# A change to a kernel

A Trainium2 kernel in raw Bass. Each change is traced through the code before it is run; then its result is given, and at the end why.

## The inputs

From the reference program:

~~~python
kernel_name = 'mk_prb_d1_jaxref_r8_52eec8'
~~~

The reference program's inputs, by name, type and shape:

~~~text
L0_attn_x: float32 [8, 1024, 128]
L0_attn_W_qkv: float32 [128, 384]
L0_attn_W_o: float32 [128, 128]
L0_ffn_centroids: float32 [8, 128]
L0_ffn_ln_g: float32 [8, 128]
L0_ffn_ln_b: float32 [8, 128]
L0_ffn_w1: float32 [8, 512, 128]
L0_ffn_b1: float32 [8, 512]
L0_ffn_w2: float32 [8, 128, 512]
L0_ffn_b2: float32 [8, 128]
~~~

## The kernel

This version passes the check below. Parts that the changes do not touch are left out, as marked.

~~~python
import concourse.bass as bass
from concourse import mybir
from contextlib import ExitStack
F32, BF16 = mybir.dt.float32, mybir.dt.bfloat16
I32, U32 = mybir.dt.int32, mybir.dt.uint32
ALU = mybir.AluOpType
ACT = mybir.ActivationFunctionType
AX = mybir.AxisListType.X
def reach(eng, sem, value):
    if value > 0:
        eng.wait_ge(sem, value)
def moe_attention_kernel(nc, x, w_qkv, w_o, centroids, ln_g, ln_b, w1, b1, w2, b2, out):
    B, L, D = x.shape
    E, F, _ = w1.shape
    P = 128
    H = 16
    DK = D // H
    NCH = L // P
    NT = B * NCH
    NTOK = B * L
    HALF = B // 2
    NQ = NT // HALF
    G = 4
    J = H // G
    FC = F // P
# ... lines 26 to 31 left out
    BATCH = G * HALF
# ... lines 33 to 42 left out
    STEPS = [(0, 0, B // 2), (0, B // 2, B)] + [(c, 0, B) for c in range(1, NCH)]
    RAW = 3
    x_v = x.rearrange("b (c p) d -> p c b d", p=P)
    slots_d = nc.dram_tensor("slots_d", ((E * RT + 1) * P, ROW), F32, kind="Internal").ap()
# ... lines 47 to 52 stand in the diff
            return ctx.enter_context(nc.sbuf_tensor(name, shape, dt))
        def sem(name):
            return ctx.enter_context(nc.semaphore(name))
        S = {}
        def s(name):
            if name not in S:
                S[name] = sem(name)
            return S[name]
# ... lines 61 to 63 left out
        WE = F + FC * D
        tokens = sb("tokens", [P, 3 * WE])
        xin = tokens[:, 0:2 * B * D].rearrange("p (a b d) -> p a b d", a=2, b=B)
        ws = tokens[:, :].rearrange("p (a w) -> p a w", a=3)
# ... lines 68 to 73 stand in the diff
        causal = sb("causal", [P, CH])
        headmask = sb("headmask", [P, P])
        gmask = sb("gmask", [P, J * DK])
        eps = sb("eps", [P, 1])
        junk = sb("junk", [P, 1])
# ... lines 79 to 89 stand in the diff
        rstd = sb("rstd", [P, NT])
        nmr = sb("nmr", [P, NT])
# ... lines 92 to 100 left out
        vz = sb("vz", [P, 2, NC, HALF, G, PAIRS, J * DK])
        TW = NC * PAIRS * CH
        pr = sb("pr", [P, 2, G, PAIR * TW])
# ... lines 104 to 106 left out
        state = sb("state", [P, B, GW])
        smid = sb("smid", [P, HALF, GW])
# ... lines 109 to 116 stand in the diff
        rank = sb("rank", [P, BATCH, E])
        scan = sb("scan", [P, 2, BATCH, E], BF16)
# ... lines 119 to 130 left out
        before = sb("before", [P, E, E])
        ahead = sb("ahead", [P, E, E])
# ... lines 133 to 139 stand in the diff
        top = sb("top", [P, NT])
        pos_i = sb("pos_i", [P, NT], I32)
# ... lines 142 to 147 left out
        xsT = wide[:, 2 * D:4 * D].rearrange("p (a d) -> p a d", a=2)
        assert NS * E >= 4 * D
        room = qx[:, :, :, :, :].rearrange("p a i j t -> p (a i j t)")
        ht = room[:, 0:2 * F].rearrange("p (a f) -> p a f", a=2)
        ye = room[:, 2 * F:2 * F + DEEP * D].rearrange("p (k d) -> p k d", d=D)
        yb = room[:, 2 * F + DEEP * D:2 * F + DEEP * D + 2 * D].rearrange("p (a d) -> p a d", a=2)
        BANK = 512
        sc = ctx.enter_context(nc.psum_tensor("sc", [P, G * BANK], F32))
        SC = [sc[:, g * BANK:(g + 1) * BANK] for g in range(G)]
        banks = [ctx.enter_context(nc.psum_tensor(f"bank{i}", [P, BANK], F32)) for i in range(4)]
        FA, FB, Y = banks[0], banks[1], banks[2:4]
        RANK = HALF * GW
        def own_columns(up, par, c):
            v = vz[CH * up:CH * (up + 1), par, c, 0, 0, 0, 2 * DK * up:2 * DK * up + DK]
            return bass.AP(tensor=vz, offset=v.offset,
                           ap=[[2 * NC * HALF * G * PAIRS * SW, CH], [PAIRS * SW, HALF * G], [SW + DK, PAIRS], [1, DK]])
# ... lines 164 to 167 left out
        def inner(k):
            return SC[2 + k % 2] if k else FA
# ... lines 170 to 178 left out
        def _(sp):
            def load_tokens(c):
                if c == 2:
                    sp.wait_ge(s("lnx_act"), 2)
                if c > 2:
                    sp.wait_ge(s("lnx_act"), c)
                    sp.wait_ge(s("lnx_pool"), 2 * (c - 2))
                if c >= 2:
                    sp.wait_ge(s("lnx_dve"), c)
                sp.dma_start(xin[:, c % 2, :, :], x_v[:, c, :, :]).then_inc(s(f"x_in{c + 1}"), 16)
            def load_resid(n):
                half = n % 2
                reach(sp, s(f"attn_out{half}"), 16 * (n // 2))
# ... lines 192 to 204 stand in the diff
                sp.wait_ge(s("tail_ready"), 1)
                regs = [sp.alloc_register(f"tail{e}") for e in range(E)]
                sp.load(regs, tail_i[0:1, 0:E])
                for e in range(E):
                    row = sp.snap(regs[e], min_val=0, max_val=((E - 1) * RT + RT - 1) * P)
                    sp.dma_start(slots_d[bass.ds(row, P), :], empty[:, :]).then_inc(s("tails"), 16)
# ... lines 211 to 217 stand in the diff
            load_tokens(1)
            sp.dma_start(wo[:, :], w_o).then_inc(s("wo_in"), 16)
# ... lines 220 to 222 left out
            def store_quad(n):
                c, half = n // 2, n % 2
                sp.wait_ge(s("res_ready"), n + 1)
                sp.dma_start(out_v[:, c, half * HALF:(half + 1) * HALF, :], res[:, half, :, :])\
                  .then_inc(s(f"attn_out{half}"), 16)
            for n in range(NQ - 1):
                if n + 3 < NCH:
                    load_tokens(n + 3)
# ... lines 231 to 238 stand in the diff
                    load_expert(n - 3)
                if n >= 9 and n - 9 + RAW < E:
                    load_expert(n - 9 + RAW)
                if n == LATE + 1:
                    fill_tails()
            tiles = [sp.alloc_register(f"tile{j}") for j in range(RING)]
            def load_slots(i):
                last = min(RING, NS - RING * i)
                sp.load(tiles[0:last], place_i[0:1, RING * i:RING * i + last])
                for j in range(last):
                    k = RING * i + j
                    a = k % DEEP
                    tile = sp.snap(tiles[j], min_val=0, max_val=E * RT)
                    reach(sp, s(f"out_done{a}"), 16 * (k // DEEP))
                    sp.dma_start(xs[:, a, :], slots_v[:, bass.ds(tile, 1), :]).then_inc(s(f"se_in{a}"), 16)
            sp.wait_ge(s("eid_ready"), 1)
            sp.wait_ge(s("tails"), 16 * (E + 1))
            for a in range(2):
                sp.wait_ge(s(f"scattered{a}"), 16 * NT // 2)
            load_slots(0)
            store_quad(NQ - 2)
            store_quad(NQ - 1)
            for i in range(1, ROUNDS):
                load_slots(i)
            for a in range(DEEP):
                sp.wait_ge(s(f"out_done{a}"), 16 * ((NS - a + DEEP - 1) // DEEP))
        @block.gpsimd
        def _(pool):
            pool.memset(ident[:, :], 0.0).then_inc(s("pool_c"), 1)
# ... lines 268 to 272 left out
            pool.affine_select(out=ident[:, :], in_=ident[:, :], compare_op=ALU.not_equal, fill=1.0, base=0,
# ... lines 274 to 306 left out
            def values_own(n):
                pool.wait_ge(s("v_sb"), n + 1)
# ... lines 309 to 317 left out
            def mask_scores(h):
                pool.wait_ge(s("se_sb"), h + 1)
                pv = pr[:, h % 2, 0, :].rearrange("p (j t) -> p j t", t=CH)
                pool.tensor_tensor(pv, pv, bcast(causal[:, :], 1, PAIR * TW // CH), ALU.mult).then_inc(s("pr_even"), 1)
            def send_rows(count):
                for t in range(sent[0], min(NT, sent[0] + count)):
                    if t % BATCH == 0:
                        pool.wait_ge(s("route_done"), t // BATCH + 1)
                        pool.wait_ge(s("rows_done"), t // BATCH + 1)
                    pool.indirect_dma_start(slots_d, bass.IndirectOffsetOnAxis(ap=pos_i[:, t:t + 1], axis=0),
                                            rows[:, t, :], None, bounds_check=E * RT * P - 1, oob_is_err=False)\
                        .then_inc(s(f"scattered{t % 2}"), 16)
                    sent[0] = t + 1
            def state_middle(n):
                half = n % 2
                pool.wait_ge(s("dsta_sb"), n + 1)
                reach(pool, s("inter_ps"), n)
                if n < 2:
                    pool.tensor_copy(smid[:, :, :], dstate[:, 0, :, :]).then_inc(s("smid_ready"), 1)
                else:
                    pool.tensor_tensor(smid[:, :, :], state[:, half * HALF:(half + 1) * HALF, :], dstate[:, 0, :, :],
                                       ALU.add).then_inc(s("smid_ready"), 1)
            def state_end(n):
# ... lines 341 to 344 left out
                pool.tensor_tensor(state[:, half * HALF:(half + 1) * HALF, :], smid[:, :, :], dstate[:, 1, :, :],
                                   ALU.add).then_inc(s("state_ready"), 1)
            values_own(0)
            for h in range(ROUTED):
                n = h // 2
                mask_scores(h)
                if h % 2 == 0:
                    state_middle(n)
                    state_end(n)
                    if n > 3:
                        send_rows(1)
                    if n + 1 < NCH:
                        ln_norm(n + 2, range(4))
                        ln_norm(n + 2, (4,))
                    else:
                        pool.wait_ge(s("q_ps"), n + 2)
                        send_rows(1)
                else:
                    if n + 1 >= NCH:
                        send_rows(1)
                    if n + 1 < LATE:
                        values_own(n + 1)
                    if n >= 3:
                        send_rows(2)
            for h in range(ROUTED, NH):
                n = h // 2
                pool.wait_ge(s("sc_ps"), h + 1)
                send_rows(1)
                if h % 2 == 0:
                    pool.wait_ge(s("av_ps"), h)
                    send_rows(1)
                    if n + 1 < NQ:
                        pool.wait_ge(s("q_ps"), n + 2)
                        send_rows(1)
# ... lines 379 to 387 stand in the diff
                pool.wait_ge(s(f"attn_out{half}"), 16 * NCH)
            def scatter_out(k):
                a = k % DEEP
                pool.wait_ge(s("ye_ready"), k + 1)
                pool.indirect_dma_start(out_rows,
                                        bass.IndirectOffsetOnAxis(ap=xs[:, a, D + 2:D + 3].bitcast(U32), axis=0),
                                        ye[:, a, :], None, bounds_check=NTOK - 1, oob_is_err=False,
                                        compute_op=ALU.add).then_inc(s(f"out_done{a}"), 16)
# ... lines 396 to 398 left out
        def _(act):
            def ln_root(st):
# ... lines 401 to 404 left out
                nc.scalar.activation(std[:, c % 2, lo:hi], mv[:, c * B + lo:c * B + hi, 1], ACT.Sqrt, bias=eps[:, 0:1])\
                    .then_inc(s("std_ready"), 1)
            def ln_norm(st, tiles):
                c = STEPS[st][0]
                act.wait_ge(s("nmr_ready"), st + 1)
                for b in tiles:
                    t = c * B + b
                    last = nc.scalar.activation(rows[:, t, 0:D], xin[:, c % 2, b, :], ACT.Identity, bias=nmr[:, t:t + 1],
                                                scale=rstd[:, t:t + 1])
                last.then_inc(s("lnx_act"), 1)
            def xT_copy(u, bank):
                act.wait_ge(s("xT_ps"), u + 1)
                nc.scalar.activation(xT[:, HALF * u:HALF * (u + 1), :],
                                     bank[:, :].rearrange("p (i t) -> p i t", t=P), ACT.Copy).then_inc(s("xT_sb"), 1)
            def affT_copy(b):
                act.wait_ge(s("affT_ps"), b + 1)
                reach(act, s("aff_ps"), b)
                nc.scalar.activation(affT[:, :], Y[0][:, :], ACT.Copy).then_inc(s("affT_sb"), 1)
            def q_expand(n, j):
# ... lines 424 to 426 left out
                ins = nc.scalar.activation(qx[:, n % 2, :, j, :], FA[:, :].rearrange("p (i t) -> p i t", t=P), ACT.Copy,
                                           scale=gmask[:, j * DK:j * DK + 1])
                if j == J - 1:
                    ins.then_inc(s("qx_sb"), 1)
            def q_copy(n):
                reach(act, s("inter_ps"), n - 1)
                nc.scalar.activation(qT[:, n % 2, :], FA[:, :], ACT.Copy).then_inc(s("qT_sb"), 1)
# ... lines 434 to 437 left out
            def k_root(n):
                act.wait_ge(s("kvar_ready"), n + 1)
                reach(act, s("krs_ready"), n)
                nc.scalar.activation(kstd[:, :], kvar[:, :], ACT.Sqrt, scale=1.0 / DK, bias=eps[:, 0:1])\
                    .then_inc(s("kstd_ready"), 1)
            def second_root(b):
                act.wait_ge(s("var2_ready"), b + 1)
                tiles = slice(b * BATCH, (b + 1) * BATCH)
                nc.scalar.activation(tmp_nt2[:, tiles], tmp_nt[:, tiles], ACT.Sqrt, bias=eps[:, 0:1])\
                    .then_inc(s("std2_ready"), 1)
            def score_copy(h):
                act.wait_ge(s("sc_ps"), h + 1)
                reach(act, s("av_ps"), h - 1)
                nc.scalar.activation(pr[:, h % 2, 0, :], SC[0], ACT.Copy).then_inc(s("se_sb"), 1)
            def values_own(n):
                act.wait_ge(s("v_sb"), n + 1)
                reach(act, s("av_ps"), 2 * (n - 1))
                nc.scalar.activation(own_columns(0, n % 2, 0), values_of(0, 0), ACT.Copy)
                nc.scalar.activation(own_columns(1, n % 2, 1), values_of(1, 1), ACT.Copy).then_inc(s("vz_own"), 1)
            def values_across(n):
                act.wait_ge(s("v_sb"), n + 1)
# ... lines 459 to 461 left out
                nc.scalar.activation(own_columns(0, n % 2, 1), values_of(0, 1), ACT.Copy)
                nc.scalar.activation(own_columns(1, n % 2, 0), values_of(1, 0), ACT.Copy).then_inc(s("vz_across"), 1)
            def small_copy():
                act.wait_ge(s("small_ps"), 1)
                nc.scalar.activation(smallT[:, 0:NSM], Y[1][:, 0:NSM], ACT.Copy).then_inc(s("small_sb"), 1)
            def kT_copy(n):
                act.wait_ge(s("kT_ps"), n + 1)
                reach(act, s("sc_ps"), 2 * (n - 1))
                nc.scalar.activation(kT[:, n % 2, :], FB[:, :], ACT.Copy).then_inc(s("kT_sb"), 1)
            def kn_copy(n):
                act.wait_ge(s("kn_ps"), n + 1)
                reach(act, s("ds_ps"), n - 1)
                nc.scalar.activation(kn[:, n % 2, :], FB[:, :], ACT.Copy).then_inc(s("kn_sb"), 1)
            def y_copy(n):
# ... lines 476 to 489 stand in the diff
            ln_norm(0, (0, 1))
            ln_root(1)
            xT_copy(0, SC[0])
# ... lines 493 to 502 left out
            for h in range(NH):
                n = h // 2
                more = n + 1 < NQ
                norm = n + 1 < NCH
                if h % 2 and more:
# ... lines 508 to 511 left out
                if h % 2 == 0:
                    if more:
                        kT_copy(n + 1)
                    if norm:
# ... lines 516 to 518 left out
                    if more:
                        kn_copy(n + 1)
                        k_square(n + 1)
                    if norm:
# ... lines 523 to 525 left out
                else:
                    if more:
# ... lines 528 to 532 left out
                    if more:
                        q_copy(n + 1)
                    if more:
                        values_across(n + 1)
# ... lines 537 to 563 stand in the diff
                for j in range(last):
                    k = RING * i + j
                    act.wait_ge(s(f"se_in{k % DEEP}"), 16 * (k // DEEP + 1))
                a = RING * i % DEEP
                nc.scalar.activation(xs[:, a:a + last, D + 1], xs[:, a:a + last, D + 1], ACT.Sigmoid)\
                    .then_inc(s("gates"), 1)
# ... lines 570 to 579 stand in the diff
                if i:
                    e = load_experts(act, regs, i)
                for a in range(min(RING, NS - RING * i)):
                    k = RING * i + a
# ... lines 584 to 590 stand in the diff
        def _(dve):
            chain = [0]
            def link(ins):
                chain[0] += 1
                ins.then_inc(s("dve_chain"), 1)
                dve.wait_ge(s("dve_chain"), chain[0])
# ... lines 597 to 607 left out
            nc.vector.memset(smallT[:, NSM:2 * 32], 0.0).then_inc(s("small_sb"), 1)
# ... lines 609 to 629 left out
            def ln_shift(st):
                c, lo, hi = STEPS[st]
                nc.vector.scalar_tensor_tensor(out=nmr[:, c * B + lo:c * B + hi], in0=mv[:, c * B + lo:c * B + hi, 0],
                                               scalar=-1.0, in1=rstd[:, c * B + lo:c * B + hi], op0=ALU.mult,
                                               op1=ALU.mult).then_inc(s("nmr_ready"), 1)
# ... lines 635 to 644 left out
            nc.vector.tensor_reduce(out=gmask[:, :], in_=headmask[:, :].rearrange("p (g k) -> p k g", g=G), axis=AX,
                                    op=ALU.add).then_inc(s("masks_ready"), 1)
# ... lines 647 to 661 left out
            def kT_copy(n):
                dve.wait_ge(s("kT_ps"), n + 1)
                reach(dve, s("sc_ps"), 2 * (n - 1))
                nc.vector.tensor_copy(kT[:, n % 2, :], FB[:, :]).then_inc(s("kT_sb"), 1)
            def kn_copy(n):
                dve.wait_ge(s("kn_ps"), n + 1)
                reach(dve, s("ds_ps"), n - 1)
                nc.vector.tensor_copy(kn[:, n % 2, :], FB[:, :]).then_inc(s("kn_sb"), 1)
            def k_var(n):
                dve.wait_ge(s("sq_ready"), n + 1)
                nc.vector.tensor_reduce(out=kvar[:, :], in_=sq[:, :].rearrange("p (h d) -> p h d", d=DK), axis=AX,
                                        op=ALU.add).then_inc(s("kvar_ready"), 1)
# ... lines 674 to 676 left out
            def v_scale(n, bank):
                dve.wait_ge(s("v_ps"), n + 1)
# ... lines 679 to 682 left out
                nc.vector.tensor_tensor(vp[:, :].rearrange("p (q d) -> p q d", d=DK),
                                        bank[:, :].rearrange("p (q d) -> p q d", d=DK), bcast(krs[:, :], 2, DK),
                                        ALU.mult).then_inc(s("v_sb"), 1)
            def score_mask(h):
# ... lines 687 to 689 left out
                for b in range(PAIR if h == NH - 1 else 1):
                    w = slice(b * TW, (b + 1) * TW) if h == NH - 1 else slice(0, PAIR * TW)
                    j = (w.stop - w.start) // CH
                    nc.vector.tensor_tensor(pr[:, h % 2, a:G, w].rearrange("p g (j t) -> p g j t", t=CH),
                                            sc[:, a * BANK:G * BANK].rearrange("p (g w) -> p g w", w=BANK)[:, :, w]
                                            .rearrange("p g (j t) -> p g j t", t=CH),
                                            bcast(bcast(causal[:, :], 1, j), 1, G - a), ALU.mult).then_inc(s("so_sb"), 1)
            def dstate_first(n):
                dve.wait_ge(s("ds_ps"), n + 1)
                reach(dve, s("smid_ready"), n)
                nc.vector.tensor_tensor(dstate[:, 0, :, :], Y[n % 2][:, 0:HALF * GW].rearrange("p (i k) -> p i k", k=GW),
                                        bcast(smask[:, :], 1, HALF), ALU.mult).then_inc(s("dsta_sb"), 1)
            def dstate_second(n):
                reach(dve, s("state_ready"), n)
                nc.vector.tensor_tensor(dstate[:, 1, :, :], FA[:, 0:HALF * GW].rearrange("p (i k) -> p i k", k=GW),
                                        bcast(smask[:, :], 1, HALF), ALU.mult).then_inc(s("dstb_sb"), 1)
            def state_steps(n):
                st = state[:, (n % 2) * HALF:(n % 2 + 1) * HALF, :]
                dve.wait_ge(s("dsta_sb"), n + 1)
                reach(dve, s("inter_ps"), n)
                nc.vector.tensor_tensor(smid[:, :, :], st, dstate[:, 0, :, :], ALU.add).then_inc(s("smid_ready"), 1)
                if n < NQ - 2:
# ... lines 712 to 714 left out
                    nc.vector.tensor_tensor(st, smid[:, :, :], dstate[:, 1, :, :], ALU.add).then_inc(s("state_ready"), 1)
            def result(n):
                half = n % 2
                dve.wait_ge(s("out_ps"), n + 1)
# ... lines 719 to 734 stand in the diff
                return bcast(v, 1, n)
            def aff_copy(b):
                dve.wait_ge(s("aff_ps"), b + 1)
                nc.vector.tensor_copy(aff[:, b * BATCH:(b + 1) * BATCH, :].rearrange("p (g i) e -> p i g e", g=G),
                                      Y[0][:, :].rearrange("p (i g r) -> p i g r", i=HALF, g=G)[:, :, :, 0:E])\
                    .then_inc(s("aff_sb"), 1)
            def choose(b):
                tiles = slice(b * BATCH, (b + 1) * BATCH)
                dve.wait_ge(s("aff_sb"), b + 1)
                link(nc.vector.tensor_reduce(out=rows[:, tiles, D + 1], in_=aff[:, tiles, :], axis=AX, op=ALU.max))
                link(nc.vector.tensor_tensor(rt1[:, :, :], aff[:, tiles, :], over_e(rows[:, tiles, D + 1]), ALU.is_ge))
                link(nc.vector.tensor_tensor(rt1[:, :, :], rt1[:, :, :], over_t(desc[:, :], BATCH), ALU.mult))
                link(nc.vector.tensor_reduce(out=top[:, tiles], in_=rt1[:, :, :], axis=AX, op=ALU.max))
                link(nc.vector.tensor_tensor(ohb[:, tiles, :], rt1[:, :, :], over_e(top[:, tiles]), ALU.is_equal))
            def count(b):
# ... lines 750 to 752 left out
                while step < BATCH:
# ... lines 754 to 756 left out
                    ins = nc.vector.tensor_tensor(nxt[:, step:BATCH, :], cur[:, step:BATCH, :],
                                                  cur[:, 0:BATCH - step, :], ALU.add)
                    if last_step and b == 0:
                        ins.then_inc(s("counted"), 1)
                    else:
                        link(ins)
                    cur = nxt
                    step *= 2
                if b:
                    dve.wait_ge(s("counted"), b)
                    nc.vector.tensor_tensor(cur, cur, over_t(total[:, first - 1, :], BATCH), ALU.add)\
                        .then_inc(s("counted"), 1)
            def second_norm(b):
                tiles = slice(b * BATCH, (b + 1) * BATCH)
                link(nc.vector.tensor_tensor(tmp_nt[:, tiles], rstd[:, tiles], rstd[:, tiles], ALU.mult))
                nc.vector.tensor_tensor(tmp_nt[:, tiles], tmp_nt[:, tiles], mv[:, tiles, 1], ALU.mult)\
                    .then_inc(s("var2_ready"), 1)
            def second_rstd(b):
                tiles = slice(b * BATCH, (b + 1) * BATCH)
                dve.wait_ge(s("std2_ready"), b + 1)
                nc.vector.reciprocal(rows[:, tiles, D], tmp_nt2[:, tiles]).then_inc(s("rows_done"), 1)
            def ranks(b):
# ... lines 779 to 781 left out
                nc.vector.tensor_tensor(rank[:, :, :], FA[:, RANK:RANK + BATCH * E].rearrange("p (t e) -> p t e", e=E),
                                        ohb[:, b * BATCH:(b + 1) * BATCH, :], ALU.mult).then_inc(s("rank_sb"), 1)
# ... lines 784 to 788 left out
            def tiles_of_experts():
                nc.vector.scalar_tensor_tensor(out=tail_i[:, :], in0=cnt_i[:, :], scalar=float(1 - P), in1=tail0_i[:, :],
                                               op0=ALU.add, op1=ALU.add).then_inc(s("tail_ready"), 1)
# ... lines 792 to 803 left out
            def places_of_slots():
                link(nc.vector.tensor_tensor(eidf, eidf, over_t(cnt[:, 0, :], NS), ALU.mult))
            def slots_placed():
                link(nc.vector.tensor_reduce(out=place[:, 0:NS], in_=eidf, axis=AX, op=ALU.add))
                link(nc.vector.tensor_tensor(place[:, 0:NS], place[:, 0:NS], iotk[:, :], ALU.add))
                nc.vector.tensor_scalar(place_i[:, 0:NS], place[:, 0:NS], float(E * RT), None, ALU.min)\
                    .then_inc(s("eid_ready"), 1)
            def se_scale(k):
                a = k % DEEP
                dve.wait_ge(s(f"se_in{a}"), 16 * (k // DEEP + 1))
                reach(dve, s("sex_ps"), k - 1)
                nc.vector.tensor_scalar(xss[:, k % 2, :], xs[:, a, 0:D], xs[:, a, D:D + 1], None, ALU.mult)\
                    .then_inc(s("xss_ready"), 1)
            def se_weights(k, e):
                reach(dve, s("d_ps"), k - 2)
                nc.vector.tensor_copy(ws[:, k % 3, :], wts[:, bass.ds(e * WE, WE)]).then_inc(s("ws_ready"), 1)
            def se_shift(k, e):
# ... lines 821 to 823 left out
                nc.vector.scalar_tensor_tensor(out=yb[:, k % 2, :], in0=b2b[:, e, :], scalar=xs[:, a, D + 1:D + 2],
                                               in1=xs[:, a, 0:D], op0=ALU.mult, op1=ALU.add).then_inc(s("yb_ready"), 1)
            def se_result(k):
# ... lines 827 to 830 left out
                nc.vector.scalar_tensor_tensor(out=ye[:, a, :], in0=banks[k % 2][:, 0:D],
                                               scalar=xs[:, a, D + 1:D + 2], in1=yb[:, k % 2, :], op0=ALU.mult,
                                               op1=ALU.add).then_inc(s("ye_ready"), 1)
# ... lines 834 to 844 left out
            for h in range(NH):
                n = h // 2
                more = n + 1 < NQ
                norm = n + 1 < NCH
# ... lines 849 to 855 stand in the diff
                        score_mask(h)
                        dstate_first(n)
                    if n < NQ - 2:
# ... lines 859 to 863 left out
                    if norm:
# ... lines 865 to 869 left out
                    if n in (2, 4, 6):
                        second_norm(n // 2 - 1)
# ... lines 872 to 877 stand in the diff
                        slots_begun()
                    if n == LATE + 2:
                        experts_of_slots()
                    if n == LATE + 3:
                        places_of_slots()
                    if n == LATE + 4:
# ... lines 884 to 891 stand in the diff
                    score_mask(h)
                    if more:
# ... lines 894 to 901 stand in the diff
                        se_scale(1)
                    if n and not out_early(n):
                        result(n - 1)
                    if n == NQ - 2:
# ... lines 906 to 920 left out
            result(NQ - 1)
# ... lines 922 to 937 left out
        def _(pe):
            mm = nc.tensor.matmul
            pe.wait_ge(s("ident_ready"), 1)
            def keep_busy(count):
                for _ in range(count):
# ... lines 943 to 949 stand in the diff
                if u >= 2 and u % 2:
                    pe.wait_ge(s("lnx_act"), u // 2 + 2)
                if u < 2 or u % 2:
                    pe.wait_ge(s("lnx_dve"), u + 1 if u < 2 else u // 2 + 2)
                for i in range(HALF):
                    last = nc.tensor.transpose(bank[:, i * P:(i + 1) * P], rows[:, HALF * u + i, 0:D], ident[:, :])
                last.then_inc(s("xT_ps"), 1)
            def affinities(b):
                n = 2 * b + 1
                pe.wait_ge(s("res_ready"), n)
                pe.wait_ge(s("xT_sb"), HALF * (b + 1))
                pe.wait_ge(s("small_sb"), 2)
                for g in range(G):
                    u = G * b + g
# ... lines 964 to 966 left out
            def affinities_back(b):
                pe.wait_ge(s("affT_sb"), b + 1)
                for i in range(HALF):
# ... lines 970 to 978 stand in the diff
                if n in (4, 6, 8, 10):
                    pe.wait_ge(s("rank_sb"), n // 2 - 1)
                mm(FA[:, :], wqkv[:, 0:D], xT[:, HALF * n:HALF * (n + 1), :].rearrange("p i t -> p (i t)"), start=True,
                   stop=True).then_inc(s("q_ps"), 1)
            def kT_project(n):
                if n == 1:
                    pe.wait_ge(s("kn_sb"), 1)
                elif n:
                    second_left(n - 2)
                pe.wait_ge(s("xT_sb"), n + 1)
                mm(FB[:, :], wqkv[:, D:2 * D], xT[:, HALF * n:HALF * (n + 1), :].rearrange("p i t -> p (i t)"), start=True,
                   stop=True).then_inc(s("kT_ps"), 1)
            def k_transpose(n):
                pe.wait_ge(s("kT_sb"), n + 1)
                for i in range(HALF):
                    last = nc.tensor.transpose(FB[:, i * D:(i + 1) * D], kT[:, n % 2, i * P:(i + 1) * P], ident[:, :])
                last.then_inc(s("kn_ps"), 1)
            def v_project(n, bank):
                if n:
                    pe.wait_ge(s("kn_sb"), n + 1)
# ... lines 999 to 1013 stand in the diff
                bank_y_free(n)
                if n == 0:
                    pe.wait_ge(s("qT_sb"), 1)
                    pe.wait_ge(s("xT_sb"), 2)
# ... lines 1018 to 1023 left out
                for i in range(HALF):
                    for a in range(P // GW):
                        for c, bank in ((0, Y[n % 2]), (1, FA))[:2 if n < NQ - 2 else 1]:
                            r, k = slice(CH * c, CH * (c + 1)), slice(i * D + GW * a, i * D + GW * (a + 1))
# ... lines 1028 to 1030 left out
            def scores(h):
# ... lines 1032 to 1037 left out
                for b in range(PAIR):
                    i = h % 2 * PAIR + b
                    for c in range(NC):
                        tok = slice(i * P + CH * c, i * P + CH * (c + 1))
                        at = b * TW + c * PAIRS * CH
                        for up in range(2):
                            for g in range(G):
                                r = slice(SW * g, SW * (g + 1))
                                last = mm(SC[g][CH * up:CH * (up + 1), at:at + PAIRS * CH],
# ... lines 1047 to 1053 left out
            def inter_first(n):
                half = n % 2
                if n >= 2:
                    pe.wait_ge(s("dsta_sb"), n + 1)
                    pe.wait_ge(s("state_ready"), n - 1)
                    pe.wait_ge(s("qT_sb"), n + 1)
# ... lines 1060 to 1065 left out
            def inter_second(n):
                half = n % 2
                pe.wait_ge(s("smid_ready"), n + 1)
                pe.wait_ge(s("qT_sb"), n + 1)
# ... lines 1070 to 1074 left out
                last.then_inc(s("inter_ps"), 1)
# ... lines 1076 to 1102 left out
            def rank_tokens(b):
                tiles = slice(b * BATCH, (b + 1) * BATCH)
                pe.wait_ge(s("counted"), b + 1)
                to = FA[:, RANK:RANK + BATCH * E]
# ... lines 1107 to 1110 left out
                if b == NB - 1:
                    last = mm(FA[:, RANK + BATCH * E:RANK + BATCH * E + E], onesb[:, :], total[:, NT - 1, :], start=True, stop=True)
                last.then_inc(s("rank_ps"), 1)
            x_transpose(0, SC[0])
            keep_busy(9)
            pe.wait_ge(s("wqkv_in"), 16)
            pe.wait_ge(s("xT_sb"), 1)
# ... lines 1118 to 1124 left out
            for h in range(NH):
                n = h // 2
                more = n + 1 < NQ
                norm = n + 1 < NCH
                scores(h)
                if h % 2 == 0:
                    if more:
# ... lines 1132 to 1136 left out
                    if more:
# ... lines 1138 to 1140 left out
                    if more:
                        q_project(n + 1)
                else:
# ... lines 1144 to 1146 left out
                    if more:
                        v_project(n + 1, FB)
# ... lines 1149 to 1166 stand in the diff
                        small_transpose()
            def se_trans(k):
                pe.wait_ge(s("xss_ready"), k + 1)
                reach(pe, s("sex_sb"), k - 1)
                to = SC[k % 2][:, 0:P] if k > 1 else FB[:, k * P:(k + 1) * P]
                nc.tensor.transpose(to, xss[:, k % 2, :], ident[:, :]).then_inc(s("sex_ps"), 1)
            def se_up(k):
                pe.wait_ge(s("sex_sb"), k + 1)
                pe.wait_ge(s("ws_ready"), k + 1)
                reach(pe, s("ht_sb"), k - 1)
                for c in range(FC):
                    last = mm(inner(k)[:, c * P:(c + 1) * P], ws[:, k % 3, c * P:(c + 1) * P], xsT[:, k % 2, :],
                              start=True, stop=True)
                last.then_inc(s("h_ps"), 1)
            def se_down(k):
                pe.wait_ge(s("ht_sb"), k + 1)
                reach(pe, s("ye_ready"), k - 1)
                for c in range(FC):
                    last = mm(banks[k % 2][:, 0:D], ht[:, k % 2, c * P:(c + 1) * P],
# ... lines 1186 to 1196 stand in the diff
            for k in range(NS):
                if k > 1:
# ... lines 1199 to 1222 left out
~~~

## The check

Each version is built for the chip and then run in the instruction-level simulator with its race detector on. The run must end, and the outputs must be finite and agree with the reference within bounds. A version can fail by a data race, a semaphore race, a deadlock, NaN or inf, wrong values, a read of memory that it has not written, or a refusal by the build. The simulator fills memory that was never written with NaN and refuses most reads of bytes that still belong to an earlier tile.

## Change 1, to the kernel above

~~~diff
--- before.py
+++ after.py
@@ -47,6 +47,9 @@
     out_v = out.rearrange("b (c p) d -> p c b d", p=P)
     slots_v = slots_d.rearrange("(k p) r -> p k r", p=P)
     out_rows = out.rearrange("b l d -> (b l) d")
+    SQ = 32
+    w1_blocks = w1.rearrange("e (j b) (i a) -> e b j i a", b=SQ, a=SQ)
+    w2_blocks = w2.rearrange("e (j b) (i r) -> e b j i r", b=SQ, i=4)
     ctx = ExitStack()
     with ctx:
         def sb(name, shape, dt=F32):
@@ -68,6 +71,10 @@
         rows = sb("rows", [P, NT, ROW])
         xT = sb("xT", [P, NT, P])
         wts = xT[:, :, :].rearrange("p t k -> p (t k)")
+        def w1T_blocks(e):
+            return wts[:, WE * e:WE * e + F].rearrange("p (c i b) -> p i c b", c=FC, b=SQ)
+        def w2T_blocks(e):
+            return wts[:, WE * e + F:WE * (e + 1)].rearrange("p (c j b) -> p j c b", c=FC, b=SQ)
         wqkv = sb("wqkv", [P, 3 * D])
         wo = sb("wo", [P, D])
         ident = sb("ident", [P, P])
@@ -79,11 +86,10 @@
         small = sb("small", [E * FC + 3 * E, D])
         NSM = E * FC + 3 * E
         smallT = sb("smallT", [P, 2 * 32])
-        b1T = sb("b1T", [P, E * FC])
         cenT = smallT[:, E * FC:E * FC + 32]
         gT = smallT[:, E * FC + E:E * FC + 2 * E]
+        lbT = smallT[:, E * FC + 2 * E:E * FC + 3 * E]
         b2b = sb("b2b", [P, E, D])
-        lbb = sb("lbb", [P, E, D])
         stats = sb("stats", [P, 2, B, 6])
         mv = sb("mv", [P, NT, 2])
         std = sb("std", [P, 2, B])
@@ -109,8 +115,8 @@
         dstate = sb("dstate", [P, NC, HALF, GW])
         smask = sb("smask", [P, GW])
         res = sb("res", [P, 2, HALF, D])
-        w1raw = sb("w1raw", [P, RAW, FC, D])
-        w2raw = sb("w2raw", [P, RAW, F])
+        w1raw = sb("w1raw", [P, RAW, F // SQ, SQ])
+        w2raw = sb("w2raw", [P, RAW, D // SQ, FC * SQ])
         affT = sb("affT", [P, HALF * P])
         aff = sb("aff", [P, NT, E])
         rt1 = sb("rt1", [P, BATCH, E])
@@ -133,7 +139,6 @@
         base = sb("base", [P, E], BF16)
         tail0_i = sb("tail0_i", [P, E], I32)
         tail_i = sb("tail_i", [P, E], I32)
-        fold = sb("fold", [P, FC])
         id_i = sb("id_i", [P, NT], I32)
         tmp_nt = sb("tmp_nt", [P, NT])
         tmp_nt2 = sb("tmp_nt2", [P, NT])
@@ -192,13 +197,11 @@
                 sp.dma_start(res[:, half, :, :], x_v[:, n // 2, half * HALF:(half + 1) * HALF, :])\
                   .then_inc(s(f"resid_in{half}"), 16)
             def load_expert(e):
-                reach(sp, s("w1_ps"), e - RAW + 1)
-                reach(sp, s("w2_ps"), e - RAW + 1)
-                reach(sp, s("b1_fold"), e - RAW + 1)
-                sp.dma_start(w1raw[:, e % RAW, :, :], w1.rearrange("e (c p) d -> p e c d", p=P)[:, e, :, :])\
-                  .then_inc(s(f"w_in{e % RAW}"), 16)
-                sp.dma_start(w2raw[:, e % RAW, :], w2.rearrange("e d f -> d e f")[:, e, :])\
-                  .then_inc(s(f"w_in{e % RAW}"), 16)
+                reach(sp, s("wts_ready"), e - RAW + 1)
+                for i in range(G):
+                    r = slice(SQ * i, SQ * (i + 1))
+                    sp.dma_start(w1raw[r, e % RAW, :, :], w1_blocks[e, :, :, i, :]).then_inc(s(f"w_in{e % RAW}"), 16)
+                    sp.dma_start(w2raw[r, e % RAW, :, :], w2_blocks[e, :, :, i, :]).then_inc(s(f"w_in{e % RAW}"), 16)
             def fill_tails():
                 sp.wait_ge(s("zero_ready"), 2)
                 sp.dma_start(slots_d[E * RT * P:(E * RT + 1) * P, :], empty[:, :]).then_inc(s("tails"), 16)
@@ -211,7 +214,9 @@
             for st, (c, lo, hi) in enumerate(STEPS[:2]):
                 sp.dma_start(xin[:, c, lo:hi, :], x_v[:, c, lo:hi, :]).then_inc(s(f"x_in{st}"), 16)
             sp.dma_start(wqkv[:, :], w_qkv).then_inc(s("wqkv_in"), 16)
-            sp.dma_start(small[0:E * FC, :], b1.rearrange("e (c p) -> (e c) p", p=P)).then_inc(s("small_in"), 16)
+            for c in range(FC):
+                sp.dma_start(small[E * c:E * (c + 1), :].rearrange("e (i a) -> e i a", a=SQ),
+                             b1.rearrange("e (i c a) -> e c i a", c=FC, a=SQ)[:, c, :, :]).then_inc(s("small_in"), 16)
             sp.dma_start(small[E * FC:E * FC + E, :], centroids).then_inc(s("small_in"), 16)
             sp.dma_start(small[E * FC + E:E * FC + 2 * E, :], ln_g).then_inc(s("small_in"), 16)
             sp.dma_start(small[E * FC + 2 * E:NSM, :], ln_b).then_inc(s("small_in"), 16)
@@ -231,8 +236,6 @@
                 if n:
                     store_quad(n - 1)
                     load_resid(n + 1)
-                if n == 2:
-                    sp.dma_start(lbb[:, :, :], ln_b.partition_broadcast(P)).then_inc(s("lb_in"), 16)
                 if n == 4:
                     sp.dma_start(b2b[:, :, :], b2.partition_broadcast(P)).then_inc(s("b2_in"), 16)
                 if 3 <= n < 3 + RAW:
@@ -379,9 +382,9 @@
                 elif n + 1 < NQ:
                     pool.wait_ge(s("v_ps"), n + 2)
                     send_rows(1)
+                    pool.wait_ge(s("inter_ps"), n + 1)
+                    send_rows(1)
                     pool.wait_ge(s("out_ps"), n)
-                    send_rows(1)
-                    pool.wait_ge(s("w2_ps"), n - 6)
                     send_rows(1)
             assert sent[0] == NT
             for half in range(2):
@@ -476,14 +479,6 @@
                 act.wait_ge(s("av_ps"), 2 * n + 2)
                 reach(act, s("out_ps"), n - 1)
                 nc.scalar.activation(y[:, n % 2, :], Y[n % 2][:, :], ACT.Copy).then_inc(s("y_sb"), 1)
-            def w1_copy(e):
-                act.wait_ge(s("w1_ps"), e + 1)
-                nc.scalar.activation(wts[:, WE * e:WE * e + F], FA[:, :], ACT.Copy, scale=gT[:, e:e + 1])\
-                    .then_inc(s("w1_sb"), 1)
-            def w2_copy(e):
-                act.wait_ge(s("w2_ps"), e + 1)
-                act.wait_ge(s("v_ps"), 2 * e + 2)
-                nc.scalar.activation(wts[:, WE * e + F:WE * (e + 1)], FB[:, :], ACT.Copy).then_inc(s("w2_sb"), 1)
             act.wait_ge(s("eps_ready"), 1)
             nc.scalar.activation(junk[:, :], eps[:, :], ACT.Sqrt)
             ln_root(0)
@@ -537,27 +532,22 @@
                     if norm:
                         xT_copy(2 * n + 2, FA)
                         xT_copy(2 * n + 3, FB)
-                    elif n - 7 < E:
-                        w1_copy(n - 7)
-                        w2_copy(n - 7)
                     if more and n + 1 >= LATE:
                         values_own(n + 1)
                     if n == 0:
                         small_copy()
-            def se_xT(k):
-                act.wait_ge(s("sex_ps"), k + 1)
+            def se_xT(k, e):
+                act.wait_ge(s("sex_ps"), max(k + 1, 2))
                 reach(act, s("h_ps"), k - 1)
-                nc.scalar.activation(xsT[:, k % 2, :], SC[k % 2][:, 0:P], ACT.Copy).then_inc(s("sex_sb"), 1)
-            def se_xT_first():
-                act.wait_ge(s("sex_ps"), 2)
-                nc.scalar.activation(xsT[:, :, :], FB[:, 0:2 * P].rearrange("p (a t) -> p a t", t=P), ACT.Copy)\
-                    .then_inc(s("sex_sb"), 2)
+                of = SC[k % 2][:, 0:P] if k > 1 else FB[:, k * P:(k + 1) * P]
+                nc.scalar.activation(xsT[:, k % 2, :], of, ACT.Identity, scale=gT[:, bass.ds(e, 1)],
+                                     bias=lbT[:, bass.ds(e, 1)]).then_inc(s("sex_sb"), 1)
             def se_relu(k, e):
                 act.wait_ge(s("h_ps"), k + 1)
                 reach(act, s("d_ps"), k - 1)
                 for c in range(FC):
                     last = nc.scalar.activation(ht[:, k % 2, c * P:(c + 1) * P], inner(k)[:, c * P:(c + 1) * P],
-                                                ACT.Relu, bias=b1T[:, bass.ds(e * FC + c, 1)])
+                                                ACT.Relu, bias=smallT[:, bass.ds(e + E * c, 1)])
                 last.then_inc(s("ht_sb"), 1)
             def se_gates(i):
                 last = min(RING, NS - RING * i)
@@ -570,10 +560,10 @@
             act.wait_ge(s("eid_ready"), 1)
             regs = expert_registers(act)
             e = load_experts(act, regs, 0)
-            act.wait_ge(s("b1_fold"), E)
             nc.scalar.activation(junk[:, :], eps[:, :], ACT.Sigmoid)
             y_copy(NQ - 1)
-            se_xT_first()
+            se_xT(0, e[2])
+            se_xT(1, e[3])
             se_relu(0, e[2])
             se_gates(0)
             for i in range(ROUNDS):
@@ -584,7 +574,7 @@
                     if k:
                         se_relu(k, e[a + 2])
                     if k + 2 < NS:
-                        se_xT(k + 2)
+                        se_xT(k + 2, e[a + 4])
                     if a == RING // 2 and i + 1 < ROUNDS:
                         se_gates(i + 1)
         @block.vector
@@ -719,16 +709,12 @@
                 dve.wait_ge(s(f"resid_in{half}"), 16 * (n // 2 + 1))
                 nc.vector.tensor_tensor(res[:, half, :, :], Y[n % 2][:, :].rearrange("p (i d) -> p i d", d=D),
                                         res[:, half, :, :], ALU.add).then_inc(s("res_ready"), 1)
-            def b1_fold(e):
-                dve.wait_ge(s("w1_ps"), e + 1)
-                dve.wait_ge(s("lb_in"), 16)
-                for c in range(FC):
-                    last = nc.vector.scalar_tensor_tensor(out=w1raw[:, e % RAW, c, :], in0=w1raw[:, e % RAW, c, :], scalar=1.0,
-                                                          in1=lbb[:, e, :], op0=ALU.mult, op1=ALU.mult,
-                                                          accum_out=fold[:, c:c + 1])
-                link(last)
-                nc.vector.tensor_tensor(b1T[:, e * FC:(e + 1) * FC], smallT[:, e * FC:(e + 1) * FC], fold[:, :],
-                                        ALU.add).then_inc(s("b1_fold"), 1)
+            def w_transpose(e):
+                dve.wait_ge(s(f"w_in{e % RAW}"), 32 * G * (e // RAW + 1))
+                dve.wait_ge(s("v_ps"), 2 * e + 2)
+                nc.vector.transpose(w1T_blocks(e), w1raw[:, e % RAW, :, :])
+                nc.vector.transpose(w2T_blocks(e), w2raw[:, e % RAW, :, :].rearrange("p j (c a) -> p j c a", a=SQ))\
+                    .then_inc(s("wts_ready"), 1)
             def over_e(v):
                 return bcast(v, 2, E)
             def over_t(v, n=NT):
@@ -849,7 +835,6 @@
                 stat = n + 2 < NCH
                 if h % 2 == 0:
                     if n == NQ - 1:
-                        b1_fold(E - 1)
                         dstate_first(n)
                         score_mask(h)
                     else:
@@ -872,6 +857,8 @@
                         choose(n // 2 - 1)
                     if n in (3, 5, 7, 9):
                         places(n // 2 - 1)
+                    if 7 <= n < 7 + E:
+                        w_transpose(n - 7)
                     if n == LATE:
                         tiles_of_experts()
                     if n == LATE + 1:
@@ -884,8 +871,6 @@
                         slots_placed()
                     if n and out_early(n):
                         result(n - 1)
-                    if n >= 8 and n + 1 < NQ:
-                        b1_fold(n - 8)
                 else:
                     if more:
                         k_var(n + 1)
@@ -894,8 +879,7 @@
                         k_rstd(n + 1)
                         v_scale(n + 1, FB)
                     if n == NQ - 1:
-                        dve.wait_ge(s("w1_sb"), E)
-                        dve.wait_ge(s("w2_sb"), E)
+                        dve.wait_ge(s("wts_ready"), E)
                         se_weights(0, e[2])
                         se_weights(1, e[3])
                         se_scale(0)
@@ -943,7 +927,7 @@
                     nc.tensor.transpose(SC[3][:, 0:P], ident[:, :], ident[:, :])
             keep_busy(22)
             def small_transpose():
-                pe.wait_ge(s("small_in"), 64)
+                pe.wait_ge(s("small_in"), 16 * (FC + 3))
                 nc.tensor.transpose(Y[1][:, 0:NSM], small[:, :], ident[0:NSM, 0:NSM]).then_inc(s("small_ps"), 1)
             def x_transpose(u, bank):
                 pe.wait_ge(s("lnx_act") if u < 2 else s("lnx_pool"), u + 1 if u < 2 else u - 1)
@@ -970,9 +954,9 @@
                     last = nc.tensor.transpose(Y[0][:, i * P:(i + 1) * P], affT[:, i * P:(i + 1) * P], ident[:, :])
                 last.then_inc(s("aff_ps"), 1)
             def first_left(n):
-                pe.wait_ge(s("xT_sb") if n + 1 < NCH else s("w1_sb"), 2 * n + 3 if n + 1 < NCH else n - 6)
+                pe.wait_ge(s("xT_sb") if n + 1 < NCH else s("qT_sb"), 2 * n + 3 if n + 1 < NCH else n + 2)
             def second_left(n):
-                pe.wait_ge(s("xT_sb") if n + 1 < NCH else s("w2_sb"), 2 * n + 4 if n + 1 < NCH else n - 6)
+                pe.wait_ge(s("xT_sb") if n + 1 < NCH else s("v_sb"), 2 * n + 4 if n + 1 < NCH else n + 2)
             def q_project(n):
                 if n:
                     pe.wait_ge(s("dstb_sb"), min(n, NQ - 2))
@@ -999,15 +983,6 @@
                 for i in range(HALF):
                     last = mm(bank[:, i * D:(i + 1) * D], xT[:, HALF * n + i, :], wqkv[:, 2 * D:3 * D], start=True, stop=True)
                 last.then_inc(s("v_ps"), 1)
-            def w1_transpose(e):
-                pe.wait_ge(s(f"w_in{e % RAW}"), 32 * (e // RAW + 1))
-                for c in range(FC):
-                    last = nc.tensor.transpose(FA[:, c * P:(c + 1) * P], w1raw[:, e % RAW, c, :], ident[:, :])
-                last.then_inc(s("w1_ps"), 1)
-            def w2_transpose(e):
-                for c in range(FC):
-                    last = nc.tensor.transpose(FB[:, c * P:(c + 1) * P], w2raw[:, e % RAW, c * P:(c + 1) * P], ident[:, :])
-                last.then_inc(s("w2_ps"), 1)
             def state_step(n):
                 pe.wait_ge(s("kn_sb"), n + 1)
                 pe.wait_ge(s("v_sb"), n + 1)
@@ -1149,18 +1124,11 @@
                     inter_second(n)
                     if n and not out_early(n):
                         output(n - 1)
-                    if more:
+                    if norm:
                         pe.wait_ge(s("qT_sb"), n + 2)
-                    if norm:
                         x_transpose(2 * n + 2, FA)
-                    elif n - 7 < E:
-                        w1_transpose(n - 7)
-                    if more:
                         pe.wait_ge(s("v_sb"), n + 2)
-                    if norm:
                         x_transpose(2 * n + 3, FB)
-                    elif n - 7 < E:
-                        w2_transpose(n - 7)
                     if n < 8 and n % 2 == 1:
                         affinities_back(n // 2)
                     if n == 0:
@@ -1186,11 +1154,11 @@
                               ws[:, k % 3, F + c * D:F + (c + 1) * D], start=(c == 0), stop=(c == FC - 1))
                 last.then_inc(s("d_ps"), 1)
             products(NH - 1)
-            pe.wait_ge(s("w2_sb"), E)
+            pe.wait_ge(s("v_sb"), NQ)
             se_trans(0)
             se_trans(1)
             output(NQ - 1)
-            pe.wait_ge(s("w1_sb"), E)
+            pe.wait_ge(s("qT_sb"), NQ)
             se_up(0)
             pe.wait_ge(s("se_sb"), ROUTED)
             se_up(1)
~~~

### Trace

1. Hunks in order.
- Names: `SQ = 32`, `w1_blocks`, `w2_blocks` (DRAM views); `w1T_blocks`, `w2T_blocks` (views of `wts`, which is `xT`).
- Buffers: `b1T`, `lbb`, `fold` go; `lbT` is added; `w1raw`, `w2raw` are reshaped.
- SP: `load_expert` issues eight DMAs and waits `wts_ready`; `b1` arrives in FC DMAs; the `lbb` load goes.
- Pool: a `w2_ps` wait goes and an `inter_ps` wait comes.
- ACT: `w1_copy`, `w2_copy`, `se_xT_first` go; `se_xT(k, e)` takes scale and bias; `se_relu` takes its bias from `smallT`.
- DVE: `b1_fold` goes; `w_transpose(e)` comes at n = 7..7+E-1; the wait before `se_weights` changes.
- PE: `small_in` count; `first_left`, `second_left`; both weight transposes go; tail waits change.

2. Sizes. `q_project` fills `FA[:, :]` (512 columns) from HALF tiles of 128, so HALF = 4, B = 8, D = 128. The old `elif n - 7 < E` began when `n + 1 < NCH` failed, so NCH = 8, NQ = 16, NT = 64. Old folds at n = 8..14 plus `b1_fold(E - 1)` at 15 give E = 8. `w1_copy` filled F columns from a whole bank: F = 512, FC = 4. WE = 512 + 4·128 = 1024, and 8·1024 = 8192 = 64·128, so `wts` fits `xT` exactly. NSM = 32 + 24 = 56. SBUF shrinks.

3. Is the w1 layout right? The slice `w1_blocks[e, :, :, i, :]` is [32, 16, 32], as is `w1raw[r, e % RAW, :, :]`. Partition 32i+b holds w1[32j+b, 32i+a] at (j, a). A 32×32 block transpose (the Trainium skill on VectorE says blocks are transposed independently) puts it at partition 32i+a, which is d. The output view "p (c i b) -> p i c b" is walked with j = 4i'+c, so column 128c+32i'+b holds f = 128i'+32c+b. Hidden order is permuted within chunks.

4. Do b1 and w2 carry the same permutation? b1 as "e (i c a) -> e c i a" puts f = 128i+32c+a in row 8c+e, column 32i+a; after the transpose, partition 32i+a, column e+8c. `se_relu` reads `e + E * c`, at most 31: equal. For w2, partition 32i+b holds w2[32j+b, 128i+32c+a]; transposed, partition 32i+a, column 128c+32j+b, which is f = 128i+32c+a against d = 32j+b. `se_down` reads `F + c * D`. All three agree.

5. Are gamma and beta right? Rows 40..47 are `ln_g`, 48..55 `ln_b`, matching `gT` and `lbT`. Old: (w1·g)x + b1 + w1·lb. New: w1(g·x + lb) + b1. Equal. `yb` reads `xs`, not `xsT`. `small_copy` copies columns 0..55 on ACT itself, early. `small_in` now counts 4+3 = 7 DMAs, 112 = 16·(FC+3).

6. Are the operands legal? Both transposes are SBUF to SBUF in fp32, 512 elements per partition on each side, innermost run 32. The w1 input is [128, 16, 32] against an output of [128, 4, 4, 32]; counts match, while the dimension lists differ. The Trainium skill does not say whether equal ranks are demanded, and no printed line shows a refusal. Register-held [P,1] scale and bias follow the form of the existing `b1T[:, bass.ds(...)]`. `e[a + 4]` reaches two entries beyond the old ACT use; the list's length is in left-out lines, though `e[2]`, `e[3]` for k = 0, 1 index consistently.

7. Does `w_transpose(e)` overwrite live `xT`? It writes tiles 8e..8e+7, read by q, kT and v projections 2e and 2e+1. It waits `v_ps` at 2e+2, and the skill's TensorE page says matmuls complete in program order, so the earlier q and kT reads are covered. `affinities(b)` reads tiles 16b..16b+15; for e = 6, 7 that is b = 3, whose result DVE has consumed in `choose(3)` at n = 8, before n = 13. e = 0 at n = 7 follows b = 0 long after. Closed.

8. Are raw slots guarded? Expert e brings 8 DMAs × 16 = 128 = `32 * G`. e = 0 waits 128, e = 3 waits 256, e = 6 waits 384. SP reloads the slot only at `wts_ready` ≥ e-2, so loads never overlap on one semaphore. `wts_ready` rides the second of two in-order DVE transposes.

9. Can that cycle hang? SP issues e = 3 at its n = 9, after `store_quad(8)`, needing `result(8)`, which DVE does at n = 9; `w_transpose(3)` is at n = 10. Last: e = 7 at SP n = 13 needs `wts_ready` 5, given at DVE n = 11, and `result(12)`, done at n = 13; use is n = 14.

10. At n = 14, does `w_transpose(7)` wait on the future? It needs `v_ps` 16, given by `v_project(15)` in PE's odd half of n = 14. That needs `kn_sb` 16, from ACT's even half; `kT_project(15)` needs `second_left(13)`, `v_sb` 15, set by DVE at n = 13. `q_project(15)` needs `dstb_sb` 14, given at n = 13. `scores(29)` needs mask 28, issued on DVE ahead of the transpose. `inter_second(14)` stands after `v_project`. PE lines 1144 to 1146 are unseen, but no printed dependence returns to DVE work behind this wait. No cycle.

11. Are FA and FB still released? `first_left(n)` now waits `qT_sb` n+2, exactly the wait the removed `w1_transpose` had before it took FA: n = 7 gives 9, n = 14 gives 16. `second_left(7)` waits `v_sb` 9, after `v_scale(8)` read FB; `kT_project(9)` follows. The norm branch retains both waits before its two transposes, and n = 6 still uses `xT_sb` 16. At the tail `v_sb` 16 precedes `se_trans` into FB and `qT_sb` 16 precedes `se_up(0)` into FA.

12. Does splitting the first copy collide? `max(k + 1, 2)` holds ACT off FB until both transposes finish. After `sex_sb` 1, PE may write FA while ACT reads FB: different banks. `se_down(1)` writes FB only after `ht_sb` 2, later than `se_xT(1)` on ACT.

13. Pool pacing: three `send_rows(1)` before and three after, so `sent` still reaches NT. `inter_ps` n+1 is given in PE's odd half n, with no dependence on these sends.

14. Weighing: layout, counts and bank releases close on printed lines. The riskiest new access is the transpose into `xT`, closed by `dve.wait_ge(s("v_ps"), 2 * e + 2)`. What remains open is the rank difference of the w1 transpose and the length of `e`. The forecast is a pass.

Verdict before the run: it passes the check (chance of passing: 82 in 100).

### Result

The version passed the check. It also gave the right result on a Trainium2 chip.

## Why change 1 passed

A near version failed with a data race:

~~~text
PsumBankConflict: PSUM bank conflict (core 0): Activation READ(bank1) and the earlier PE WRITE(bank1) both use PSUM bank 5, partitions 0-31, and nothing orders them: the earlier instruction is PE instruction #2891 and engine Activation is only synchronized with PE instructions through #2890.
Prior Instruction I-11790 :  PE Matmult wait:S[xss_ready]>=2 out=[dt.float32@bank1_set+128:[[512, 128], [1, 128]]] in=[dt.float32@ident_set:[[128, 128], [1, 128]], dt.float32@wide_set+128:[[568, 128], [1, 128]]] start_tensor_calc=True stop_tensor_calc=True is_transpose=True tile_size=(128, 128) tile_position=(0, 0)  update:S[sex_ps]++1
[cut]
~~~

From that version to this one:

~~~diff
--- before.py
+++ after.py
@@ -538,5 +538,5 @@
                         small_copy()
             def se_xT(k, e):
-                act.wait_ge(s("sex_ps"), k + 1)
+                act.wait_ge(s("sex_ps"), max(k + 1, 2))
                 reach(act, s("h_ps"), k - 1)
                 of = SC[k % 2][:, 0:P] if k > 1 else FB[:, k * P:(k + 1) * P]
~~~

The easiest place to break was the first use of `FB` as the expert transpose bank. `se_trans(0)` writes `FB` columns 0 to 127 and `se_trans(1)` columns 128 to 255. The old `se_xT_first` waited `sex_ps` 2 and read both. Split into two `se_xT` calls, the first read needs only `sex_ps` 1 for its own data, but the bank is still being written.

The near version waited `k + 1`, so 1 at k = 0. Its message fits: the PE write is a transpose waiting `xss_ready` 2, output at `bank1_set+128`, which is `se_trans(1)`; Activation reads `bank1` synchronised only through PE #2890, likely `se_trans(0)`. The columns differ, but the bank and partitions do not. `max(k + 1, 2)` makes the read wait for both transposes. Afterwards PE turns to `Y`, `FA` and the `SC` banks, and `se_down(1)` reaches `FB` only after `ht_sb` 2, which ACT issues behind `se_xT(1)`.

The deciding rule is in the message and on the skill's PSUM page: two engines may not touch one bank and quadrant together, whatever the columns. The page says hardware does not arbitrate; no chip run of the near version is shown.

The rest holds too: w1, b1 and w2 share one hidden permutation, and `dve.wait_ge(s("v_ps"), 2 * e + 2)` keeps the transposes off live `xT`.

The trace in hindsight. Step 12 decided it: it named `max(k + 1, 2)` as the line that holds ACT off `FB`, although step 14 ranked the write into `xT` as riskier. The last sentence of step 3 is false: by its own formula chunk c takes 32 rows from each group of 128, so the hidden order is permuted across chunks, which is harmless because b1 and w2 follow it. Step 6 left two doubts, the unequal ranks of the w1 transpose and the length of `e`; the build, the correct values and the chip run settle both. Step 7 was wrong to read `choose(3)` at n = 8 from the printed lines: `choose(n // 2 - 1)` stands under `if n in (2, 4, 6):`, which stops at `choose(2)`, so `choose(3)` is in left-out lines. Its conclusion holds without it, because e = 6 waits `v_ps` 14, which PE gives at n = 12, after `affinities_back(3)` at n = 7. Step 10 rested on left-out lines for "scores(29) needs mask 28" and for 1144 to 1146; the run ended without a race or hang there.

To carry over. When one copy out of a PSUM bank is split into several, each copy must still be ordered against every write another engine makes to that bank in a quadrant it reads, and not only against those to the columns it reads.
